# Cross-attention, linear state recurrence and four refinement steps with gating

A Trainium2 kernel in raw Bass, and a series of changes to it. Each change is traced through the code, then its result is given.

The kernel takes `G` tiles of `P` token rows through cross-attention, then through a residual, a layer norm and a scanned linear recurrence whose sums are spilled to `x2_d`. Four refinement steps in `Fori` loops then work on `th`, the last token of each batch row, while gate products run beside them and a gated tail writes the output. The five engines have separate instruction streams ordered only by semaphores, some of them running counts kept by `Count`. One tensor `mem` is cut into overlapping views, so `zst`, `zT` and `th` reuse columns of `x_in`, `xd` and `x1` from the tile phase. Feed-forward weights come in as pieces, some streamed each step through `ring` and some kept in `resident` slots.

## The inputs

The reference program's inputs, by name, type and shape:

~~~text
x: float32 [32, 32, 1024]
ctx_512: float32 [32, 257, 256]
L0_xattn_Wq: float32 [1024, 1024]
L0_xattn_Wkv_expand: float32 [2048, 256]
L0_xattn_Wout: float32 [1024, 1024]
L0_attn_nu_log: float32 [128]
L0_attn_theta_log: float32 [128]
L0_attn_B_re: float32 [128, 1024]
L0_attn_B_im: float32 [128, 1024]
L0_attn_C_re: float32 [1024, 128]
L0_attn_C_im: float32 [1024, 128]
L0_attn_D: float32 [1024]
L0_ffn_in_gamma: float32 [1024]
L0_ffn_in_beta: float32 [1024]
L0_ffn_agg_w: float32 [1024, 1024]
L0_ffn_agg_b: float32 [1024]
L0_ffn_pn_gamma: float32 [1024]
L0_ffn_pn_beta: float32 [1024]
L0_ffn_d1_w: float32 [1024, 4096]
L0_ffn_d1_b: float32 [4096]
L0_ffn_d2_w: float32 [4096, 1024]
L0_ffn_d2_b: float32 [1024]
L0_ffn_bc_w: float32 [1024, 1024]
L0_ffn_bc_b: float32 [1024]
L0_ffn_gate_w: float32 [1024, 1024]
L0_ffn_gate_b: float32 [1024]
L0_ffn_out_gamma: float32 [1024]
L0_ffn_out_beta: float32 [1024]
~~~

## The kernel

This version passes the check below. Parts that the changes do not touch are left out, as marked.

~~~python
from contextlib import ExitStack
import concourse.bass as bass
from concourse import mybir
F32 = mybir.dt.float32
I32 = mybir.dt.int32
ALU = mybir.AluOpType
ACT = mybir.ActivationFunctionType
AX = mybir.AxisListType
P = 128
BANK = 512
TWO_PI = 6.283185307179586
MASKED = -1.0e38
LN_EPS = 1e-5
FFN_EPS = 1e-6
class Count:
    def __init__(self, sem):
        self.sem, self.n, self.term = sem, 0, 0
    def one(self, instruction, by=1):
        instruction.then_inc(self.sem, by)
        self.n += by
        return self.term + self.n
    def enter(self, turn, per_turn):
        self.start, self.per_turn, self.term = self.n, per_turn, turn * per_turn
    def leave(self, turns):
        assert self.n - self.start == self.per_turn, (self.n - self.start, self.per_turn)
        self.n, self.term = self.start + turns * self.per_turn, 0
def build(nc, x, ctx_512, Wq, Wkv, Wout, nu_log, theta_log, B_re, B_im, C_re, C_im, Dskip,
          in_gamma, in_beta, agg_w, agg_b, pn_gamma, pn_beta, d1_w, d1_b, d2_w, d2_b,
          bc_w, bc_b, gate_w, gate_b, out_gamma, out_beta, out):
    NB, SQ, D = x.shape
    L = ctx_512.shape[2]
    HEADS = 16
    HD = D // HEADS
    KD, KL = D // P, L // P
    BT = P // SQ
    G = NB // BT
    NST = nu_log.shape[0]
    HID = d1_w.shape[1]
    NJ = 4
    W4 = D // NJ
    H4 = HID // NJ
    STEPS = 4
# ... lines 43 to 46 left out
    with ExitStack() as ctx:
        mem = ctx.enter_context(nc.sbuf_tensor("mem", [P, 53200], F32))
        ps = ctx.enter_context(nc.psum_tensor("ps", [P, 8 * BANK], F32))
        top = [0]
        def take(cols, at=None):
            lo = top[0] if at is None else at
            if at is None:
                top[0] += cols
            assert lo + cols <= 53200, lo + cols
            return mem[:, lo:lo + cols]
        def shaped(ap, **dims):
            return ap.rearrange("p (" + " ".join(dims) + ") -> p " + " ".join(dims), **dims)
        R_WQ = 0
        R_WKV = KD * D
        R_O = R_WKV + KL * 2 * D
        R_WO = R_O + G * D
        R_BC = R_WO + KD * D
        R_T = R_BC + 4 * D
# ... lines 65 to 79 left out
        R_U = top[0]
        x_in = take(D)
        xn = take(D)
        xnT = shaped(take(D), k=KD, t=P)
        raw_wo = take(D)
        scores = shaped(take(HEADS * SQ), h=HEADS, k=SQ)
        probs = take(HEADS * SQ)
        probsT = shaped(take(HEADS * P), h=HEADS, q=P)
        o_st = take(D, R_T)
        oT = shaped(take(D, R_T + D), k=KD, t=P)
        xd = take(D, R_U + D)
        x2 = take(D, R_U + 2 * D)
        xd_last = take(D, R_U + 3 * D)
        x1 = take(D, R_U + 4 * D)
        x1n = take(D, R_U + 5 * D)
        x1nT = shaped(take(D, R_U + 6 * D), k=KD, t=P)
        top[0] = R_U + 7 * D
        R_STATE = top[0]
        state = [shaped(take(2 * BT * 48), c=2, b=BT, t=48) for _ in range(2)]
        stmp = shaped(take(2 * P), c=2, b=BT, t=SQ)
        R_H = top[0]
        hT = shaped(take(2 * P), c=2, b=BT, t=SQ)
        R_SKIP = top[0]
        dskip = take(D)
        zst = take(D, R_U)
        zT = shaped(take(D, R_U + D), k=KD, t=P)
        hid = take(H4, R_T)
        hidT = shaped(take(H4, R_T + D), c=H4 // P, m=P)
        th = take(W4, R_U + 4 * D)
        thb = take(W4, R_U + 4 * D + W4)
        tn = take(W4, R_U + 4 * D + 2 * W4)
        bcast = shaped(take(D, R_U + 5 * D), j=NJ, n=W4)
# ... lines 112 to 131 left out
        SLOT = 2 * D
# ... lines 133 to 135 left out
        RING, RES = len(ring), len(resident)
        EARLY = 5
        D1P = 2 * KD
        D2P = HID // P // 2
        PIECES = D1P + D2P
# ... lines 141 to 163 left out
        x2_d = nc.dram_tensor("x2_spill", [G, P, D], F32, kind="Internal").ap()
        gate_d = nc.dram_tensor("gate_spill", [G, P, D], F32, kind="Internal").ap()
        def bank(i, cols=BANK):
            return ps[:, i * BANK:i * BANK + cols]
        TA, TB = bank(0), bank(1)
        def sem(name):
            return ctx.enter_context(nc.semaphore(name))
# ... lines 171 to 229 left out
        tz_ready = sem("tz_ready")
        fin_ready = sem("fin_ready")
        xd_half, bzero, tsum_ready = sem("xd_half"), sem("bzero"), sem("tsum_ready")
        zshift_ready, tz_used = sem("zshift_ready"), sem("tz_used")
        passed_dve, passed_pool, passed_pe = sem("passed_dve"), sem("passed_pool"), sem("passed_pe")
        out_done = sem("out_done")
        z_added, centred = sem("z_added"), sem("centred")
        block = ctx.enter_context(nc.Block())
        NA0 = NB0 = KD + 4
        PER_TILE = 3
        NB1 = NB0 + PER_TILE * G
        N_RING = PIECES - RES
        RESIDENT_Q = [1, 4, 7, 10, 12, 15, 18, 20, 23, 26, 28, 31]
        BC_DONE = 2 * (KD // 2) + STEPS * N_RING
        NB2 = NB1 + 2 * G
        AGG = KD // 2
        chunk_of = [(j, c) for j in range(NJ) for c in range(2)]
        def piece_source(q):
            if q < D1P:
                i, k = divmod(q, KD)
                return d1_w[k * P:(k + 1) * P, :].rearrange("p (j n) -> p j n", j=NJ)[:, :, i * BANK:(i + 1) * BANK]
            c, jp = divmod(q - D1P, 2)
            return d2_w.rearrange("(j c p) n -> p c j n", j=NJ, c=H4 // P)[:, c, 2 * jp:2 * jp + 2, :]
        def as_piece(slot, q):
            return shaped(slot, j=NJ, n=BANK) if q < D1P else shaped(slot, j=2, n=D)
        @block.sync
        def _(sp):
            def load_ctx(g):
                for j in range(BT):
                    sp.dma_start(ctx_in[32 * j:32 * j + SQ, :], ctx_512[g * BT + j, 0:SQ, :])\
                      .then_inc(ctx_loaded, 16)
            def load_prep(g):
                sp.dma_start(raw_wo, wo_t[g, :, :]).then_inc(wo_loaded, 16)
                for n, w in enumerate((C_re, C_im)):
                    sp.dma_start(raw_bc[:, n * P:(n + 1) * P], w[bass.ts(g, P), :]).then_inc(bc_loaded, 16)
                for n, w in enumerate((B_re, B_im)):
                    sp.dma_start(raw_bc[:, (2 + n) * P:(3 + n) * P], w[:, bass.ts(g, P)])\
                      .then_inc(bc_loaded, 16)
            sp.dma_start(x_in, x_t[0, :, :]).then_inc(x_loaded, 16)
            for n in range(KD + 4):
                s = n % 4
# ... lines 271 to 282 left out
            sp.wait_ge(xn_ready, 1)
            sp.dma_start(x_in, x_t[1, :, :]).then_inc(x_loaded, 16)
            sp.dma_start(dskip, Dskip[None, :].broadcast_to([P, D])).then_inc(dskip_loaded, 16)
            def next_tile(it):
                sp.wait_ge(a_free, NA0 + PER_TILE * it + PER_TILE)
                sp.wait_ge(b_free, NB0 + PER_TILE * it + PER_TILE)
                load_ctx(it + 1)
                load_prep(it + 1)
                sp.wait_ge(xn_ready, it + 2)
            with sp.Fori(0, G - 2) as it:
                next_tile(it)
                sp.dma_start(x_in, x_t[it + 2, :, :]).then_inc(x_loaded, 16)
            next_tile(G - 2)
            sp.dma_start(x_in, x_t[0, :, :]).then_inc(x_loaded, 16)
            for name, w in (("in_g", in_gamma), ("in_b", in_beta), ("agg_b", agg_b), ("pn_g", pn_gamma),
                            ("pn_b", pn_beta), ("d2_b", d2_b), ("bc_b", bc_b)):
                for j in range(NJ):
                    sp.dma_start(packed[name][32 * j:32 * j + 32, :],
                                 w[None, j * W4:(j + 1) * W4].broadcast_to([32, W4])).then_inc(par_loaded, 16)
            bc_v = bc_w.rearrange("(n j p) d -> n p j d", j=2, p=P)
            def store_x2(g):
                sp.wait_ge(c_read, 2 * g + 3)
                sp.dma_start(x2_d[g, :, :], x2).then_inc(x2_stored, 16)
            sp.wait_ge(y_read, 2)
            sp.dma_start(x_in, x_t[1, :, :]).then_inc(x_loaded, 16)
            with sp.Fori(2, G) as g:
                sp.wait_ge(y_read, 2 * g)
                sp.dma_start(x_in, x_t[g, :, :]).then_inc(x_loaded, 16)
                store_x2(g - 2)
            store_x2(G - 2)
            sp.wait_ge(ost_ready, G)
            def load_resident(r):
                sp.dma_start(as_piece(resident[r], RESIDENT_Q[r]), piece_source(RESIDENT_Q[r])).then_inc(res_late, 16)
            load_resident(EARLY + 1)
            load_resident(EARLY + 2)
            sp.wait_ge(y_full, 2 * G)
            sp.dma_start(gw, gate_w.rearrange("(k p) n -> p k n", p=P)).then_inc(gw_loaded, 16)
            load_resident(EARLY + 3)
            store_x2(G - 1)
            load_resident(EARLY + 4)
            sp.wait_ge(x2_stored, 16 * G)
            last = x2_d.rearrange("g (b s) d -> (g b) s d", s=SQ)
            for j in range(NJ):
                sp.dma_start(th[32 * j:32 * j + 32, :], last[:, SQ - 1, j * W4:(j + 1) * W4])\
                  .then_inc(th_loaded, 16)
            sp.wait_ge(xd_ready, G)
            sp.dma_start(gate_bias, gate_b[None, :].broadcast_to([P, D])).then_inc(gbias_loaded, 16)
            for j in range(NJ):
                sp.dma_start(d1_bias[32 * j:32 * j + 32, :],
                             d1_b[None, j * H4:(j + 1) * H4].broadcast_to([32, H4])).then_inc(gbias_loaded, 16)
            sp.wait_ge(zv_ready, 1)
            for r in (EARLY, RES - 2, RES - 1):
                load_resident(r)
            with sp.Fori(0, STEPS) as step:
                m = 0
                for q in range(PIECES):
                    if q in RESIDENT_Q:
                        continue
                    s = (AGG + m) % RING
                    sp.wait_ge(slot_used, N_RING * step + AGG + m - RING + 1)
                    sp.dma_start(as_piece(ring[s], q), piece_source(q)).then_inc(slot_in[s], 16)
                    m += 1
            for n in range(AGG):
                m = AGG + STEPS * N_RING + n
                sp.wait_ge(slot_used, m - RING + 1)
# ... lines 348 to 365 left out
        def _(pool):
            chain = Count(pool_chain)
            def then(instruction):
                pool.wait_ge(pool_chain, chain.one(instruction))
            def ones_where_zero(ap, base, pattern):
                return nc.gpsimd.affine_select(out=ap, in_=ap, compare_op=ALU.not_equal, fill=1.0, base=base,
                                               pattern=pattern, channel_multiplier=1)
# ... lines 373 to 386 left out
            nc.gpsimd.memset(group_mask, 0.0).then_inc(const_ready, 1)
            def power_of(dst, src, exponent):
                return nc.gpsimd.tensor_tensor(dst, src, exponent, ALU.pow)
            pool.wait_ge(var_ready, 1)
            power_of(rstd, veps, power).then_inc(rstd_ready, 1)
            pool.wait_ge(const_ready, 1)
            for j in range(NJ):
                then(nc.gpsimd.memset(group_mask[32 * j:32 * j + 32, j:j + 1], 1.0))
            then(nc.gpsimd.memset(same_row, 0.0))
            for m in range(1 - NJ, NJ - 1):
                then(ones_where_zero(same_row, 32 * m, [[-1, P]]))
            ones_where_zero(same_row, 32 * (NJ - 1), [[-1, P]]).then_inc(const_ready, 1)
            pool.wait_ge(ssm_pool, 1)
            power_of(gam, ssm[:, 12:13], half).then_inc(gam_ready, 1)
            with pool.Fori(1, G) as g:
                pool.wait_ge(var_ready, g + 1)
                power_of(rstd, veps, power).then_inc(rstd_ready, 1)
            def load_o(g):
                nc.gpsimd.tensor_copy(o_st, o_all[:, g, :]).then_inc(ost_ready, 1)
            def residual(g, xd=xd):
                pool.wait_ge(var_ready, G + g + 1)
                power_of(rstd, veps, power).then_inc(rstd_ready, 1)
                if xd is not xd_last:
                    pool.wait_ge(c_read, 2 * g + 1)
                pool.wait_ge(x1n_ready, g + 1)
                nc.gpsimd.tensor_tensor(xd, x1n, dskip, ALU.mult).then_inc(xd_half, 1)
                pool.wait_ge(xd_half, g + 1)
                nc.gpsimd.tensor_tensor(xd, xd, x1, ALU.add).then_inc(xd_ready, 1)
            pool.wait_ge(dskip_loaded, 16)
            pool.wait_ge(o_evac, 2)
            load_o(0)
            pool.wait_ge(b_full, NB1 + 1)
            load_o(1)
            residual(0)
            with pool.Fori(1, G - 1) as g:
                pool.wait_ge(b_full, NB1 + 2 * g)
                pool.wait_ge(o_evac, 2 * G)
                load_o(g + 1)
                residual(g)
            residual(G - 1, xd_last)
            pool.wait_ge(zv_ready, 1)
            power_of(zscale, vz, powers8).then_inc(zr_ready, 1)
            pool.wait_ge(c_full, 2 * G)
            then(nc.gpsimd.memset(spread, 0.0))
            for j in range(NJ):
                then(ones_where_zero(spread.rearrange("p g (q s) -> p g q s", q=BT), -32 * j,
                                     [[-BT, G], [-1, BT], [0, SQ]]))
            pool.wait_ge(var_ready, 2 * G + 1)
            power_of(rstd, veps, power).then_inc(rstd_ready, 1)
            pool.wait_ge(var_ready, 2 * G + 2)
            power_of(rstd, veps, power).then_inc(rstd_ready, 1)
            with pool.Fori(0, STEPS) as step:
                pool.wait_ge(var_ready, step + (2 * G + 3))
                power_of(rstd, veps, power).then_inc(rstd_ready, 1)
            pool.wait_ge(gate_stored, 16 * (G + 1))
            nc.gpsimd.memset(bcast, 0.0).then_inc(bzero, 1)
            def skipped(t):
                pool.wait_ge(tz_ready, t + 1)
                nc.gpsimd.tensor_tensor(x_back[:, t, :], x_back[:, t, :], t_beta, ALU.add).then_inc(skip_ready, 1)
            pool.wait_ge(tail_in, 32)
            for t in range(G):
                if t + 1 < G:
                    pool.wait_ge(bb_read, 2 * t + 4)
                    pool.wait_ge(tz_ready, t + 2)
                    nc.gpsimd.tensor_tensor(gate_back[:, t + 1, :], gate_back[:, t + 1, :], t_z[t + 1], ALU.add)\
                        .then_inc(z_added, 1)
                skipped(t)
                pool.wait_ge(var_ready, t + (2 * G + STEPS + 3))
                power_of(t_rstd[t % 2], t_rstd[t % 2], power).then_inc(rstd_ready, 1)
        @block.scalar
        def _(act):
            A = Count(a_free)
            qk, vv = Count(qk_evac), Count(v_evac)
            def copy(dst, src):
                return nc.scalar.activation(dst, src, ACT.Copy)
            def bank_a(dst, src=None):
                act.wait_ge(a_full, A.term + A.n + 1)
                A.one(copy(dst, shaped(TA, k=4, n=P) if src is None else src))
# ... lines 465 to 481 left out
            def transposed(g):
                bank_a(xnT[:, 0:4, :])
                bank_a(ctxT, shaped(TA[:, 0:L], k=KL, n=P))
            def projected(g):
                for dst in (qT, kT):
                    for f in range(2):
                        act.wait_ge(qk_full, qk.term + qk.n + 1)
                        qk.one(copy(dst[:, 4 * f:4 * f + 4, :], shaped(bank(2 + f), c=4, t=P)))
                    if dst is qT:
                        bank_a(woT[:, 4:8, bass.ts(g, P)])
                for n in range(2):
                    act.wait_ge(v_full, vv.term + vv.n + 1)
                    vv.one(copy(v[:, n * BANK:(n + 1) * BANK], bank(4 + n)))
            def exponentials(g):
                act.wait_ge(shifted_ready, g + 1)
                nc.scalar.activation(probs, scores.rearrange("p h k -> p (h k)"), ACT.Exp,
                                     scale=float(HD) ** -0.5).then_inc(exp_ready, 1)
# ... lines 499 to 513 left out
            for r in range(EARLY):
                act.dma_start(as_piece(resident[r], RESIDENT_Q[r]), piece_source(RESIDENT_Q[r])).then_inc(res_in, 16)
            agg_v = agg_w.rearrange("(n j p) d -> n p j d", j=2, p=P)
            for m in (3, 0):
# ... lines 518 to 523 left out
            def bu(g):
                act.wait_ge(bu_full, g + 1)
                for c in range(2):
                    last = nc.scalar.activation(state[0][:, c, :, 16:16 + SQ],
                                                shaped(bank(6)[:, c * P:(c + 1) * P], b=BT, t=SQ),
                                                ACT.Copy, scale=gam)
                last.then_inc(bu_evac, 1)
            act.wait_ge(gam_ready, 1)
            act.sem_inc(bu_evac, 1)
# ... lines 533 to 544 left out
            def z_tile(dst, src, t):
                at = slice(t, t + 1) if isinstance(t, int) else bass.ds(t, 1)
                return nc.scalar.activation(dst, src, ACT.Identity, scale=zscale[:, at], bias=zshift[:, at])
            def z_load(t, transposed_before):
                act.wait_ge(b_full, transposed_before)
                act.dma_start(zst, x2_d[t, :, :]).then_inc(zx_loaded, 16)
            def z_norm(t):
                act.wait_ge(zx_loaded, 16 * t + 16)
                z_tile(zst, zst, t).then_inc(z_ready, 1)
            def gate_store(t):
                act.wait_ge(g_read, 2 * t + 4)
                act.dma_start(gate_d[t, :, :], gate_out).then_inc(gate_stored, 16)
            def before_hidden(step):
                bank_a(zT[:, 0:4, :])
                z_load(2 * step + 1, NB2 + 3 * step + 1)
                bank_a(tT, shaped(TA[:, 0:2 * P], c=2, m=P))
                z_norm(2 * step + 1)
                bank_a(zT[:, 0:4, :])
                gate_store(2 * step)
            def hidden(step, more):
                if more:
                    z_load(2 * step + 2, NB2 + 3 * step + 2)
                for i in range(2):
                    act.wait_ge(hsum_ready, 2 * step + i + 1)
                    part = hid[:, i * BANK:(i + 1) * BANK]
                    nc.scalar.activation(part, part, ACT.Gelu).then_inc(hid_ready, 1)
                bank_a(hidT[:, 0:4, :])
                if more:
                    z_norm(2 * step + 2)
                gate_store(2 * step + 1)
            act.wait_ge(x2_stored, 16 * G)
            z_load(0, NB2)
            act.wait_ge(zshift_ready, 1)
            z_norm(0)
            bank_a(tT, shaped(TA[:, 0:2 * P], c=2, m=P))
            before_hidden(0)
            with act.Fori(0, STEPS - 1) as step:
                A.enter(step, 4)
                hidden(step, True)
                before_hidden(step + 1)
                A.leave(STEPS - 1)
            hidden(STEPS - 1, False)
            bank_a(tT, shaped(TA[:, 0:2 * P], c=2, m=P))
            def sigmoid_and_z(t):
                act.wait_ge(back_in[t % 2], 32 * (t // 2 + 1))
                nc.scalar.activation(gate_back[:, t, :], gate_back[:, t, :], ACT.Sigmoid).then_inc(sig_ready, 1)
                z_tile(t_z[t], x_back[:, t, :], t).then_inc(tz_ready, 1)
            act.wait_ge(g_read, 2 * G + 2)
# ... lines 593 to 595 left out
        def _(dve):
            chain = Count(dve_chain)
            B = Count(b_free)
            def then(instruction):
                dve.wait_ge(dve_chain, chain.one(instruction))
            def bank_b(dst, src=None):
                dve.wait_ge(b_full, B.term + B.n + 1)
                B.one(nc.vector.tensor_copy(dst, shaped(TB, k=4, n=P) if src is None else src))
            def settled():
                dve.sem_inc(passed_dve, 1)
            def moments(src, eps):
                for i in range(2):
                    ins = nc.vector.bn_stats(s6[:, i, :], src[:, i * BANK:(i + 1) * BANK])
                    chain.one(ins) if i == 0 else then(ins)
                settled()
                then(nc.vector.bn_aggr(mv, s6))
                nc.vector.tensor_scalar_add(veps, mv[:, 1:2], eps).then_inc(var_ready, 1)
            def norm(dst, src, n):
                dve.wait_ge(rstd_ready, n + 1)
                return nc.vector.tensor_scalar(dst, src, mv[:, 0:1], rstd, ALU.subtract, ALU.mult)
            def layer_norm(g):
                dve.wait_ge(x_loaded, 16 * g + 16)
                moments(x_in, LN_EPS)
                norm(xn, x_in, g).then_inc(xn_ready, 1)
            layer_norm(0)
            col = [ssm[:, i:i + 1] for i in range(20)]
# ... lines 622 to 666 left out
            def prepared_o(g):
                bank_b(woT[:, 0:4, bass.ts(g, P)])
            def prepared_bc(g):
                dve.wait_ge(b_full, B.term + B.n + 1)
                nc.vector.tensor_copy(cT[:, 0, bass.ts(g, P)], TB[:, 0:P])
                nc.vector.tensor_scalar_mul(cT[:, 1, bass.ts(g, P)], TB[:, P:2 * P], -1.0)
                B.one(nc.vector.tensor_copy(bT[:, :, g, :], shaped(TB[:, 2 * P:4 * P], c=2, n=P)))
            def softmax(g):
# ... lines 675 to 686 left out
                for j in range(BT):
                    r = slice(32 * j, 32 * j + 32)
                    last = nc.vector.transpose(probsT[r, :, 32 * j:32 * j + SQ], probs[r, :])
                last.then_inc(pT_ready, 1)
            def attention_out(g):
                for n in range(2):
                    dve.wait_ge(o_full, 2 * g + n + 1)
                    tt(o_all[:, g, n * BANK:(n + 1) * BANK], bank(4 + n), ri[:, 8 * n:8 * n + 8, None].broadcast_to([P, 8, HD]), ALU.mult)\
                        .then_inc(o_evac, 1)
# ... lines 696 to 702 left out
            dve.sem_inc(s_read, 1)
            def attend(it, more):
                bank_b(xnT[:, 4:8, :])
                softmax(it)
                prepared_o(it + 1)
                if more:
                    layer_norm(it + 2)
                attention_out(it)
                prepared_bc(it + 1)
# ... lines 712 to 718 left out
            def residual(g, n, meanwhile=None):
                h = slice(n * BANK, (n + 1) * BANK)
                if n == 0:
                    dve.wait_ge(x_loaded, 16 * g + 16 * (G + 1))
                dve.wait_ge(y_full, 2 * g + n + 1)
                tt(x1[:, h], x_in[:, h], bank(2 + n), ALU.add).then_inc(y_read, 1)
                dve.wait_ge(y_read, 2 * g + n + 1)
                settled()
                ins = nc.vector.bn_stats(s6[:, n, :], x1[:, h])
                if n == 0:
                    chain.one(ins)
                    return
                then(ins)
                settled()
                then(nc.vector.bn_aggr(mv, s6))
                nc.vector.tensor_scalar_add(veps, mv[:, 1:2], LN_EPS).then_inc(var_ready, 1)
                if meanwhile:
                    meanwhile()
                norm(x1n, x1, G + g).then_inc(x1n_ready, 1)
            def recurrence(g, before=()):
                dve.wait_ge(bu_evac, g + 2)
                for l in range(5):
                    if l in before:
                        before[l]()
                    s, src, dst = 2 ** l, state[l % 2], state[(l + 1) % 2]
                    a, b, nb = (apow[:, l, i:i + 1] for i in range(3))
                    now, old = slice(16, 16 + SQ), slice(16 - s, 16 - s + SQ)
                    to = dst[:, :, :, now] if l < 4 else hT
                    then(stt(stmp.rearrange("p c b t -> p (c b) t"),
                             src.rearrange("p c b t -> p (c b) t")[:, :, old], a,
                             src.rearrange("p c b t -> p (c b) t")[:, :, now], ALU.mult, ALU.add))
                    chain.one(stt(to[:, 0], src[:, 1, :, old], nb, stmp[:, 0], ALU.mult, ALU.add))
                    ins = stt(to[:, 1], src[:, 0, :, old], b, stmp[:, 1], ALU.mult, ALU.add)
                    then(ins) if l < 4 else ins.then_inc(h_ready, 1)
            def add_states(g, first, more, xd=xd, at=4):
                dve.wait_ge(xd_ready, g + 1)
                if not first:
                    dve.wait_ge(x2_stored, 16 * g)
                for n in range(2):
                    h = slice(n * BANK, (n + 1) * BANK)
                    dve.wait_ge(c_full, 2 * g + n + 1)
                    tt(x2[:, h], xd[:, h], bank(at + n), ALU.add).then_inc(c_read, 1)
                if more:
                    bank_b(oT[:, 4:8, :])
                dve.wait_ge(c_read, 2 * g + 3)
                settled()
                for i in range(2):
                    ins = nc.vector.bn_stats(s6x[:, i, :], x2[:, i * BANK:(i + 1) * BANK])
                    chain.one(ins) if i == 0 else then(ins)
                settled()
                then(nc.vector.bn_aggr(mvx, s6x))
                chain.one(nc.vector.tensor_copy(mvz[:, g, :], mvx))
            dve.sem_inc(c_read, 1)
            residual(0, 0)
            attention_out(G - 1)
            residual(0, 1, lambda: bank_b(oT[:, 4:8, :]))
            def turn(g, first, more):
                bank_b(x1nT[:, 4:8, :])
                dve.wait_ge(xd_ready, g)
                residual(g, 0)
                recurrence(g - 1)
                residual(g, 1)
                add_states(g - 1, first, more)
            turn(1, True, True)
            with dve.Fori(2, G - 1) as g:
                B.enter(g - 2, 2), chain.enter(g - 2, 21)
                turn(g, False, True)
                B.leave(G - 3), chain.leave(G - 3)
            bank_b(x1nT[:, 4:8, :])
            dve.wait_ge(xd_ready, G - 1)
            residual(G - 1, 0)
            residual(G - 1, 1)
            recurrence(G - 2, {1: lambda: bank_b(x1nT[:, 4:8, :])})
            recurrence(G - 1, {4: lambda: dve.wait_ge(c_full, 2 * G - 2)})
            add_states(G - 2, False, False)
            add_states(G - 1, False, False, xd_last, 2)
            dve.wait_ge(dve_chain, chain.n)
            ts(vz, mvz[:, :, 1], LN_EPS, None, ALU.add).then_inc(zv_ready, 1)
            dve.wait_ge(zr_ready, 1)
            then(tt(zshift, mvz[:, :, 0], zscale, ALU.mult))
            ts(zshift, zshift, -1.0, None, ALU.mult).then_inc(zshift_ready, 1)
            st_n, p_n = Count(st_in), Count(p_read)
            def packed_norm(dst, src, eps, n, meanwhile=None):
                then(nc.vector.bn_stats(s6f, src))
                st_n.one(tt(s24, s6f[:, None, :].broadcast_to([P, NJ, 6]),
                            group_mask[:, :, None].broadcast_to([P, NJ, 6]), ALU.mult))
                if meanwhile:
                    meanwhile()
                dve.wait_ge(st_full, st_n.term + st_n.n)
                settled()
                then(nc.vector.bn_aggr(mv, bank(7)[:, 0:24]))
                nc.vector.tensor_scalar_add(veps, mv[:, 1:2], eps).then_inc(var_ready, 1)
                then(norm(dst, src, n))
            dve.wait_ge(par_loaded, 16 * 7 * NJ)
            dve.wait_ge(th_loaded, 16 * NJ)
            dve.wait_ge(const_ready, 2)
            packed_norm(tn, th, LN_EPS, 2 * G)
            packed_norm(thb, tn, FFN_EPS, 2 * G + 1)
            then(tt(thb, thb, packed["in_g"], ALU.mult))
            tt(tn, thb, packed["in_b"], ALU.add).then_inc(tn_ready, 1)
            dve.wait_ge(slot_used, AGG)
            then(tt(th, bank(6)[:, 0:W4], packed["agg_b"], ALU.add))
            dve.wait_ge(gbias_loaded, 16 * (1 + NJ))
            dve.sem_inc(g_read, 2)
            dve.sem_inc(gate_stored, 16)
            def gate_sum(t, n):
                h = slice(n * BANK, (n + 1) * BANK)
                dve.wait_ge(g_full, 2 * t + n + 1)
                if n == 0:
                    dve.wait_ge(gate_stored, 16 * t + 16)
                tt(gate_out[:, h], bank(4 + n), gate_bias[:, h], ALU.add).then_inc(g_read, 1)
            def hidden_sum(step, i):
                h = slice(i * BANK, (i + 1) * BANK)
                dve.wait_ge(hp_full, 2 * step + i + 1)
                tt(hid[:, h], bank(2 + i), d1_bias[:, h], ALU.add).then_inc(hsum_ready, 1)
            with dve.Fori(0, STEPS) as step:
                B.enter(step, 3), chain.enter(step, 6), st_n.enter(step, 1)
                packed_norm(tn, th, FFN_EPS, step + 2 * G + 2, lambda: bank_b(zT[:, 4:8, :]))
                then(tt(tn, tn, packed["pn_g"], ALU.mult))
                tt(tn, tn, packed["pn_b"], ALU.add).then_inc(tn_ready, 1)
# ... lines 839 to 849 left out
                B.leave(STEPS), chain.leave(STEPS), st_n.leave(STEPS)
            nc.vector.tensor_copy(tn, th).then_inc(tn_ready, 1)
            dve.wait_ge(slot_used, BC_DONE)
            dve.wait_ge(bzero, 1)
            for j in range(NJ):
                r = slice(32 * j, 32 * j + 32)
                last = tt(bcast[r, j, :], bank(6)[r, 0:W4], packed["bc_b"][r, :], ALU.add)
            last.then_inc(bc_ready, 1)
            def gated(t):
                dve.wait_ge(sig_ready, t + 1)
                for n in range(2):
                    h = slice(n * BANK, (n + 1) * BANK)
                    dve.wait_ge(bb_full, 2 * t + n + 1)
                    tt(gate_back[:, t, h], bank(2 + 2 * (t % 2) + n), gate_back[:, t, h], ALU.mult).then_inc(bb_read, 1)
            def finish(t):
                dve.wait_ge(rstd_ready, t + (2 * G + STEPS + 3))
                dve.wait_ge(skip_ready, t + 1)
                dve.wait_ge(centred, t + 1)
                stt(x_back[:, t, :], gate_back[:, t, :], t_rstd[t % 2], x_back[:, t, :], ALU.mult, ALU.add)\
                    .then_inc(fin_ready, 1)
            dve.wait_ge(tail_in, 32)
            gated(0)
            for t in range(G):
# ... lines 873 to 887 left out
                if t >= 2:
                    dve.wait_ge(fin_ready, t - 1)
                nc.vector.tensor_scalar_add(t_rstd[e], t_mv[e][:, 1:2], FFN_EPS).then_inc(var_ready, 1)
                stt(total, total, t_mv[e][:, 0:1], t_gamma, ALU.subtract, ALU.mult).then_inc(centred, 1)
                if t >= 1:
# ... lines 893 to 895 left out
        def _(pe):
            A, B = Count(a_full), Count(b_full)
            def four(fulls, free, dst, blocks):
                if not (isinstance(fulls.term, int) and fulls.term + fulls.n == 0):
                    pe.wait_ge(free, fulls.term + fulls.n)
                for i, b in enumerate(blocks):
                    last = nc.tensor.transpose(dst[:, i * P:(i + 1) * P], b, ident)
                fulls.one(last)
            def bank_a(*blocks):
                four(A, a_free, TA, blocks)
            def bank_b(*blocks):
                four(B, b_free, TB, blocks)
            def cols(ap, *ks):
                return [ap[:, k * P:(k + 1) * P] for k in ks]
            def product(dst, lhsTs, rhss):
                for k, (l, r) in enumerate(zip(lhsTs, rhss)):
                    last = nc.tensor.matmul(dst, l, r, start=(k == 0), stop=(k == len(lhsTs) - 1))
                return last
# ... lines 914 to 925 left out
            def transposes(g):
                pe.wait_ge(xn_ready, g + 1)
                bank_a(*cols(xn, 0, 1, 2, 3))
                bank_b(*cols(xn, 4, 5, 6, 7))
                pe.wait_ge(ctx_loaded, 16 * BT * g + 16 * BT)
                bank_a(*cols(ctx_in, 0, 1))
            def prepare_bc(g):
                pe.wait_ge(bc_loaded, 64 * g + 64)
                bank_b(*cols(raw_bc, 0, 1, 2, 3))
            def heads_product(f, w, acts, ks):
                for c in range(4 * f, 4 * f + 4):
                    last = product(bank(2 + f)[:, (c % 4) * P:(c % 4 + 1) * P],
                                   [w[:, k, c * P:(c + 1) * P] for k in range(ks)],
                                   [acts[:, k, :] for k in range(ks)])
                last.then_inc(qk_full, 1)
            def queries(g, first):
                pe.wait_ge(a_free, A.term + A.n)
                pe.wait_ge(b_free, B.term + B.n)
                for f in range(2):
                    if not first:
                        pe.wait_ge(qk_evac, 4 * g - 1 + f)
                    heads_product(f, wqT, xnT, KD)
                    if f == 0:
                        pe.wait_ge(wo_loaded, 16 * g + 16)
                        bank_b(*cols(raw_wo, 0, 1, 2, 3))
                bank_a(*cols(raw_wo, 4, 5, 6, 7))
            def keys(g):
                for f in range(2):
                    pe.wait_ge(qk_evac, 4 * g + f + 1)
                    heads_product(f, wkvT, ctxT, KL)
            def values(g, first):
                for n in range(2):
                    if not first:
                        pe.wait_ge(o_evac, 2 * g - 1 + n)
                    product(bank(4 + n), [ctxT[:, k, :] for k in range(KL)],
                            [wkvT[:, k, D + n * BANK:D + (n + 1) * BANK] for k in range(KL)]).then_inc(v_full, 1)
            def score(g):
# ... lines 963 to 965 left out
                for c in range(KD):
                    for e in range(2):
                        for j in range(BT):
                            r, t = slice(64 * e, 64 * e + HD), slice(32 * j, 32 * j + SQ)
                            last = nc.tensor.matmul(bank(6 + e)[t, c * SQ:(c + 1) * SQ], qT[r, c, t], kT[r, c, t],
                                                    start=True, stop=True)
                last.then_inc(s_full, 1)
            def weighted(g):
                pe.wait_ge(pT_ready, g + 1)
                pe.wait_ge(v_evac, 2 * g + 2)
                for n in range(2):
                    for h in range(8 * n, 8 * n + 8):
                        last = nc.tensor.matmul(bank(4 + n)[:, (h % 8) * HD:(h % 8 + 1) * HD], probsT[:, h, :],
                                                v[:, h * HD:(h + 1) * HD], start=True, stop=True)
                    last.then_inc(o_full, 1)
            transposes(0)
            queries(0, True)
# ... lines 983 to 995 left out
            def load_o(g):
                pe.wait_ge(ost_ready, g + 1)
                bank_a(*cols(o_st, 0, 1, 2, 3))
                bank_b(*cols(o_st, 4, 5, 6, 7))
            def project(g, n, first=False):
                if not first:
                    pe.wait_ge(y_read, 2 * g - 1 + n)
                product(bank(2 + n), [oT[:, k, :] for k in range(KD)],
                        [woT[:, k, n * BANK:(n + 1) * BANK] for k in range(KD)]).then_inc(y_full, 1)
            def transpose_x1n(g):
                pe.wait_ge(x1n_ready, g + 1)
                bank_a(*cols(x1n, 0, 1, 2, 3))
                bank_b(*cols(x1n, 4, 5, 6, 7))
            def inputs(g):
                pe.wait_ge(bu_evac, g + 1)
                pe.wait_ge(a_free, A.term + A.n)
                pe.wait_ge(b_free, B.term + B.n)
                for c in range(2):
                    last = product(bank(6)[:, c * P:(c + 1) * P], [bT[:, c, k, :] for k in range(KD)],
                                   [x1nT[:, k, :] for k in range(KD)])
                last.then_inc(bu_full, 1)
            def outputs(g, first, at=4):
                pe.wait_ge(h_ready, g + 1)
                for n in range(2):
                    if not first:
                        pe.wait_ge(c_read, 2 * g + n)
                    product(bank(at + n), [hT[:, c].rearrange("p b t -> p (b t)") for c in range(2)],
                            [cT[:, c, n * BANK:(n + 1) * BANK] for c in range(2)]).then_inc(c_full, 1)
            score(G - 1)
            load_o(0)
# ... lines 1026 to 1039 left out
            def turn(g):
                transpose_x1n(g - 1)
                project(g, 0)
                inputs(g - 1)
                project(g, 1)
                outputs(g - 1, False)
                load_o(g + 1)
# ... lines 1047 to 1056 left out
            outputs(G - 2, False)
            pe.wait_ge(y_read, 2 * G)
            outputs(G - 1, True, 2)
            pe.wait_ge(const_ready, 2)
            fills = [Count(s) for s in slot_in]
            used = Count(slot_used)
            def stats(n):
                pe.wait_ge(st_in, n)
                nc.tensor.matmul(bank(7)[:, 0:24], same_row, small[:, 107:131], start=True, stop=True)\
                    .then_inc(st_full, 1)
            def transposed_thought(n):
                pe.wait_ge(tn_ready, n)
                bank_a(*cols(tn, 0, 1))
            def streamed(s):
                fills[s].n += 16
                pe.wait_ge(slot_in[s], fills[s].term + fills[s].n)
# ... lines 1073 to 1089 left out
            rows_product(0)
            pe.wait_ge(res_in, 16 * EARLY)
            pe.wait_ge(gw_loaded, 16)
            def z_transposes(t):
                pe.wait_ge(z_ready, t + 1)
                bank_a(*cols(zst, 0, 1, 2, 3))
                bank_b(*cols(zst, 4, 5, 6, 7))
            def gate_product(t, u):
                n, k = divmod(u, KD)
                if k == 0:
                    pe.wait_ge(g_read, 2 * t + n + 1)
                last = nc.tensor.matmul(bank(4 + n), zT[:, k, :], gw[:, k, n * BANK:(n + 1) * BANK],
                                        start=(k == 0), stop=(k == KD - 1))
                if k == KD - 1:
                    last.then_inc(g_full, 1)
            def gates(t, lo, hi):
                for u in range(lo, hi):
                    gate_product(t, u)
            def next_piece(q, m):
                if q in RESIDENT_Q:
                    return as_piece(resident[RESIDENT_Q.index(q)], q), m
                streamed((AGG + m) % RING)
                return as_piece(ring[(AGG + m) % RING], q), m + 1
            with pe.Fori(0, STEPS) as step:
# ... lines 1114 to 1125 left out
                for q in range(D1P):
                    i, k = divmod(q, KD)
                    if q == RESIDENT_Q[EARLY]:
                        pe.wait_ge(res_late, 16 * (RES - EARLY))
                    piece, m = next_piece(q, m)
                    for j in range(NJ):
# ... lines 1132 to 1134 left out
                    if k == KD - 1:
                        last.then_inc(hp_full, 1)
                    else:
                        used.one(last) if q not in RESIDENT_Q else None
# ... lines 1139 to 1155 left out
                for q in range(D1P, PIECES):
# ... lines 1157 to 1167 left out
                    if q == PIECES - 1:
                        last.then_inc(p_full, 1)
                    elif q not in RESIDENT_Q:
                        used.one(last)
# ... lines 1172 to 1188 left out
_INS = ["x", "ctx_512", "L0_xattn_Wq", "L0_xattn_Wkv_expand", "L0_xattn_Wout", "L0_attn_nu_log",
# ... lines 1190 to 1193 left out
def kernel(**inputs):
# ... lines 1195 to 1200 left out
    for name in _INS:
        a = _np.ascontiguousarray(inputs[name])
        arrays[f"in_{name}_dram"] = a
        args.append(nc.dram_tensor(f"in_{name}_dram", a.shape, _mybir.dt.from_np(a.dtype), kind="ExternalInput").ap())
    shape = inputs["x"].shape
    args.append(nc.dram_tensor("out_0_dram", shape, _mybir.dt.float32, kind="ExternalOutput").ap())
# ... lines 1207 to 1210 left out
~~~

## The check

Each version is built for the chip and then run in the instruction-level simulator with its race detector on. The run must end, and the outputs must be finite and agree with the reference within bounds. A version can fail by a data race (a PSUM bank conflict among them), a semaphore race, a deadlock, NaN or inf, wrong values, a read of memory that it has not written, or a refusal by the build. The simulator fills memory that was never written with NaN and refuses most reads of bytes that still belong to an earlier tile.

## Change 1, to the kernel above

This one passes the check and is taken as given; some later changes start from it.

~~~diff
--- before.py
+++ after.py
@@ -90,6 +90,7 @@
         xd = take(D, R_U + D)
         x2 = take(D, R_U + 2 * D)
         xd_last = take(D, R_U + 3 * D)
+        x2_last = x_in
         x1 = take(D, R_U + 4 * D)
         x1n = take(D, R_U + 5 * D)
         x1nT = shaped(take(D, R_U + 6 * D), k=KD, t=P)
@@ -239,7 +240,7 @@
         PER_TILE = 3
         NB1 = NB0 + PER_TILE * G
         N_RING = PIECES - RES
-        RESIDENT_Q = [1, 4, 7, 10, 12, 15, 18, 20, 23, 26, 28, 31]
+        RESIDENT_Q = [1, 4, 7, 10, 12, 15, 18, 20, 22, 24, 28, 31]
         BC_DONE = 2 * (KD // 2) + STEPS * N_RING
         NB2 = NB1 + 2 * G
         AGG = KD // 2
@@ -300,32 +301,41 @@
                     sp.dma_start(packed[name][32 * j:32 * j + 32, :],
                                  w[None, j * W4:(j + 1) * W4].broadcast_to([32, W4])).then_inc(par_loaded, 16)
             bc_v = bc_w.rearrange("(n j p) d -> n p j d", j=2, p=P)
-            def store_x2(g):
+            def store_x2(g, x2=x2):
                 sp.wait_ge(c_read, 2 * g + 3)
                 sp.dma_start(x2_d[g, :, :], x2).then_inc(x2_stored, 16)
-            sp.wait_ge(y_read, 2)
-            sp.dma_start(x_in, x_t[1, :, :]).then_inc(x_loaded, 16)
-            with sp.Fori(2, G) as g:
+            def next_x(g):
                 sp.wait_ge(y_read, 2 * g)
                 sp.dma_start(x_in, x_t[g, :, :]).then_inc(x_loaded, 16)
-                store_x2(g - 2)
-            store_x2(G - 2)
-            sp.wait_ge(ost_ready, G)
             def load_resident(r):
                 sp.dma_start(as_piece(resident[r], RESIDENT_Q[r]), piece_source(RESIDENT_Q[r])).then_inc(res_late, 16)
-            load_resident(EARLY + 1)
-            load_resident(EARLY + 2)
+            next_x(1)
+            d2_v = d2_w.rearrange("(j c p) n -> p c j n", j=NJ, c=H4 // P)
+            with sp.Fori(1, G // 2) as i:
+                next_x(2 * i)
+                store_x2(2 * i - 2)
+                next_x(2 * i + 1)
+                store_x2(2 * i - 1)
+                sp.wait_ge(ost_ready, 2 * i)
+                sp.dma_start(shaped(mem[:, bass.ds(i * SLOT + (R_O - SLOT), SLOT)], j=2, n=D),
+                             d2_v[:, bass.ds(i, 1), 0:2, :].rearrange("p c j n -> p (c j) n")).then_inc(res_late, 16)
+            sp.wait_ge(ost_ready, G)
+            load_resident(EARLY + 4)
             sp.wait_ge(y_full, 2 * G)
             sp.dma_start(gw, gate_w.rearrange("(k p) n -> p k n", p=P)).then_inc(gw_loaded, 16)
-            load_resident(EARLY + 3)
-            store_x2(G - 1)
-            load_resident(EARLY + 4)
-            sp.wait_ge(x2_stored, 16 * G)
+            store_x2(G - 2)
             last = x2_d.rearrange("g (b s) d -> (g b) s d", s=SQ)
+            old = NB - BT
+            sp.wait_ge(xd_ready, G)
+            sp.wait_ge(x2_stored, 16 * (G - 1))
             for j in range(NJ):
-                sp.dma_start(th[32 * j:32 * j + 32, :], last[:, SQ - 1, j * W4:(j + 1) * W4])\
+                sp.dma_start(th[32 * j:32 * j + old, :], last[0:old, SQ - 1, j * W4:(j + 1) * W4])\
                   .then_inc(th_loaded, 16)
-            sp.wait_ge(xd_ready, G)
+            sp.wait_ge(c_read, 2 * G + 1)
+            for j in range(NJ):
+                sp.dma_start(th[32 * j + old:32 * j + 32, :], x2_last[SQ - 1::SQ, j * W4:(j + 1) * W4])\
+                  .then_inc(th_loaded, 16)
+            store_x2(G - 1, x2_last)
             sp.dma_start(gate_bias, gate_b[None, :].broadcast_to([P, D])).then_inc(gbias_loaded, 16)
             for j in range(NJ):
                 sp.dma_start(d1_bias[32 * j:32 * j + 32, :],
@@ -573,6 +583,7 @@
                     z_norm(2 * step + 2)
                 gate_store(2 * step + 1)
             act.wait_ge(x2_stored, 16 * G)
+            act.wait_ge(zv_ready, 1)
             z_load(0, NB2)
             act.wait_ge(zshift_ready, 1)
             z_norm(0)
@@ -750,9 +761,9 @@
                     chain.one(stt(to[:, 0], src[:, 1, :, old], nb, stmp[:, 0], ALU.mult, ALU.add))
                     ins = stt(to[:, 1], src[:, 0, :, old], b, stmp[:, 1], ALU.mult, ALU.add)
                     then(ins) if l < 4 else ins.then_inc(h_ready, 1)
-            def add_states(g, first, more, xd=xd, at=4):
+            def add_states(g, first, more, xd=xd, at=4, x2=x2):
                 dve.wait_ge(xd_ready, g + 1)
-                if not first:
+                if not first and x2 is not x2_last:
                     dve.wait_ge(x2_stored, 16 * g)
                 for n in range(2):
                     h = slice(n * BANK, (n + 1) * BANK)
@@ -791,7 +802,7 @@
             recurrence(G - 2, {1: lambda: bank_b(x1nT[:, 4:8, :])})
             recurrence(G - 1, {4: lambda: dve.wait_ge(c_full, 2 * G - 2)})
             add_states(G - 2, False, False)
-            add_states(G - 1, False, False, xd_last, 2)
+            add_states(G - 1, False, False, xd_last, 2, x2_last)
             dve.wait_ge(dve_chain, chain.n)
             ts(vz, mvz[:, :, 1], LN_EPS, None, ALU.add).then_inc(zv_ready, 1)
             dve.wait_ge(zr_ready, 1)
@@ -810,7 +821,7 @@
                 nc.vector.tensor_scalar_add(veps, mv[:, 1:2], eps).then_inc(var_ready, 1)
                 then(norm(dst, src, n))
             dve.wait_ge(par_loaded, 16 * 7 * NJ)
-            dve.wait_ge(th_loaded, 16 * NJ)
+            dve.wait_ge(th_loaded, 32 * NJ)
             dve.wait_ge(const_ready, 2)
             packed_norm(tn, th, LN_EPS, 2 * G)
             packed_norm(thb, tn, FFN_EPS, 2 * G + 1)
~~~

## Change 2, on top of change 1

This one passes the check and is taken as given; some later changes start from it.

~~~diff
--- before.py
+++ after.py
@@ -90,7 +90,7 @@
         xd = take(D, R_U + D)
         x2 = take(D, R_U + 2 * D)
         xd_last = take(D, R_U + 3 * D)
-        x2_last = x_in
+        x2_last = xd
         x1 = take(D, R_U + 4 * D)
         x1n = take(D, R_U + 5 * D)
         x1nT = shaped(take(D, R_U + 6 * D), k=KD, t=P)
@@ -323,26 +323,31 @@
             load_resident(EARLY + 4)
             sp.wait_ge(y_full, 2 * G)
             sp.dma_start(gw, gate_w.rearrange("(k p) n -> p k n", p=P)).then_inc(gw_loaded, 16)
-            store_x2(G - 2)
             last = x2_d.rearrange("g (b s) d -> (g b) s d", s=SQ)
-            old = NB - BT
+            old = NB - 2 * BT
             sp.wait_ge(xd_ready, G)
-            sp.wait_ge(x2_stored, 16 * (G - 1))
+            sp.wait_ge(x2_stored, 16 * (G - 2))
             for j in range(NJ):
                 sp.dma_start(th[32 * j:32 * j + old, :], last[0:old, SQ - 1, j * W4:(j + 1) * W4])\
                   .then_inc(th_loaded, 16)
-            sp.wait_ge(c_read, 2 * G + 1)
-            for j in range(NJ):
-                sp.dma_start(th[32 * j + old:32 * j + 32, :], x2_last[SQ - 1::SQ, j * W4:(j + 1) * W4])\
-                  .then_inc(th_loaded, 16)
+            for g, tile in ((G - 2, x2), (G - 1, x2_last)):
+                sp.wait_ge(c_read, 2 * g + 3)
+                for j in range(NJ):
+                    sp.dma_start(th[32 * j + g * BT:32 * j + (g + 1) * BT, :],
+                                 tile[SQ - 1::SQ, j * W4:(j + 1) * W4]).then_inc(th_loaded, 16)
+            store_x2(G - 2)
             store_x2(G - 1, x2_last)
+            sp.wait_ge(c_full, 2 * G)
+            load_resident(RES - 2)
+            load_resident(RES - 1)
             sp.dma_start(gate_bias, gate_b[None, :].broadcast_to([P, D])).then_inc(gbias_loaded, 16)
             for j in range(NJ):
                 sp.dma_start(d1_bias[32 * j:32 * j + 32, :],
                              d1_b[None, j * H4:(j + 1) * H4].broadcast_to([32, H4])).then_inc(gbias_loaded, 16)
             sp.wait_ge(zv_ready, 1)
-            for r in (EARLY, RES - 2, RES - 1):
-                load_resident(r)
+            sp.wait_ge(th_loaded, 48 * NJ)
+            sp.wait_ge(x2_stored, 16 * G)
+            load_resident(EARLY)
             with sp.Fori(0, STEPS) as step:
                 m = 0
                 for q in range(PIECES):
@@ -436,15 +441,15 @@
             residual(G - 1, xd_last)
             pool.wait_ge(zv_ready, 1)
             power_of(zscale, vz, powers8).then_inc(zr_ready, 1)
+            pool.wait_ge(var_ready, 2 * G + 1)
+            power_of(rstd, veps, power).then_inc(rstd_ready, 1)
+            pool.wait_ge(var_ready, 2 * G + 2)
+            power_of(rstd, veps, power).then_inc(rstd_ready, 1)
             pool.wait_ge(c_full, 2 * G)
             then(nc.gpsimd.memset(spread, 0.0))
             for j in range(NJ):
                 then(ones_where_zero(spread.rearrange("p g (q s) -> p g q s", q=BT), -32 * j,
                                      [[-BT, G], [-1, BT], [0, SQ]]))
-            pool.wait_ge(var_ready, 2 * G + 1)
-            power_of(rstd, veps, power).then_inc(rstd_ready, 1)
-            pool.wait_ge(var_ready, 2 * G + 2)
-            power_of(rstd, veps, power).then_inc(rstd_ready, 1)
             with pool.Fori(0, STEPS) as step:
                 pool.wait_ge(var_ready, step + (2 * G + 3))
                 power_of(rstd, veps, power).then_inc(rstd_ready, 1)
@@ -583,7 +588,6 @@
                     z_norm(2 * step + 2)
                 gate_store(2 * step + 1)
             act.wait_ge(x2_stored, 16 * G)
-            act.wait_ge(zv_ready, 1)
             z_load(0, NB2)
             act.wait_ge(zshift_ready, 1)
             z_norm(0)
@@ -821,7 +825,7 @@
                 nc.vector.tensor_scalar_add(veps, mv[:, 1:2], eps).then_inc(var_ready, 1)
                 then(norm(dst, src, n))
             dve.wait_ge(par_loaded, 16 * 7 * NJ)
-            dve.wait_ge(th_loaded, 32 * NJ)
+            dve.wait_ge(th_loaded, 48 * NJ)
             dve.wait_ge(const_ready, 2)
             packed_norm(tn, th, LN_EPS, 2 * G)
             packed_norm(thb, tn, FFN_EPS, 2 * G + 1)
@@ -830,6 +834,7 @@
             dve.wait_ge(slot_used, AGG)
             then(tt(th, bank(6)[:, 0:W4], packed["agg_b"], ALU.add))
             dve.wait_ge(gbias_loaded, 16 * (1 + NJ))
+            dve.wait_ge(x2_stored, 16 * G)
             dve.sem_inc(g_read, 2)
             dve.sem_inc(gate_stored, 16)
             def gate_sum(t, n):
~~~

## Change 3, on top of change 1

~~~diff
--- before.py
+++ after.py
@@ -336,13 +336,15 @@
                 sp.dma_start(th[32 * j + old:32 * j + 32, :], x2_last[SQ - 1::SQ, j * W4:(j + 1) * W4])\
                   .then_inc(th_loaded, 16)
             store_x2(G - 1, x2_last)
+            sp.wait_ge(c_full, 2 * G)
+            load_resident(RES - 2)
+            load_resident(RES - 1)
             sp.dma_start(gate_bias, gate_b[None, :].broadcast_to([P, D])).then_inc(gbias_loaded, 16)
             for j in range(NJ):
                 sp.dma_start(d1_bias[32 * j:32 * j + 32, :],
                              d1_b[None, j * H4:(j + 1) * H4].broadcast_to([32, H4])).then_inc(gbias_loaded, 16)
             sp.wait_ge(zv_ready, 1)
-            for r in (EARLY, RES - 2, RES - 1):
-                load_resident(r)
+            load_resident(EARLY)
             with sp.Fori(0, STEPS) as step:
                 m = 0
                 for q in range(PIECES):
~~~

The change issues `load_resident(RES - 2)` and `load_resident(RES - 1)` after a wait for `c_full` at `2 * G`, leaving only resident `EARLY` behind `zv_ready`. Two things are to be checked: whether the last access to those two residents' columns is complete once `c_full` reaches `2 * G`, and whether the wait on `res_late` still covers all late residents in the new order.

`store_x2(G - 1, x2_last)` stands just before the new wait and itself waits for `c_read` at `2 * G + 1` = 17, one `sem_inc` and sixteen sums. The sixteenth sum waits for `c_full` at `2 * G`, so the new wait is already met and cannot block. That count is the last product of `outputs(G - 1, True, 2)`. It needed `h_ready`, hence `bu_evac` and the last `inputs` product, and matmuls complete in order, so `bT`, `x1nT`, `cT` and `hT` are read out. `ost_ready`, `y_full` and `xd_ready` closed the attention and Pool operands. Still running are statistics over `x_in`, its store and the filling of `th`; `zst` on those columns and `th` live through the steps beside the residents. The two slots are free.

`res_late` gets three loads from the `Fori`, then entry 9, then `RES - 2`, `RES - 1` and `EARLY`: seven of 16, or 112. PE waits for `16 * (RES - EARLY)` = 112 at `q` = 15, the first late piece it uses. The full total covers all seven in any order.

Verdict: it passes the check.

Result: the version passed the check.

## Change 4, on top of change 1

~~~diff
--- before.py
+++ after.py
@@ -821,7 +821,7 @@
                 nc.vector.tensor_scalar_add(veps, mv[:, 1:2], eps).then_inc(var_ready, 1)
                 then(norm(dst, src, n))
             dve.wait_ge(par_loaded, 16 * 7 * NJ)
-            dve.wait_ge(th_loaded, 32 * NJ)
+            dve.wait_ge(th_loaded, 16 * NJ)
             dve.wait_ge(const_ready, 2)
             packed_norm(tn, th, LN_EPS, 2 * G)
             packed_norm(thb, tn, FFN_EPS, 2 * G + 1)
~~~

The change lowers the vector engine's wait on `th_loaded` from `32 * NJ` to `16 * NJ` ahead of the first `packed_norm`. Two things are to be checked: whether every row of `th`, those copied from `x2_last` included, has landed when `packed_norm` reads it, and whether the `th` loads from `x_in` finish before `z_load(0)` writes `zst` there.

Eight transfers raise `th_loaded`, each by 16. Four carry rows 0 to 27 of each group of 32 from `x2_d`; four carry rows 28 to 31 from `x2_last`. Between the groups SP waits only for `c_read` at `2 * G + 1`, never for `th_loaded`, and DVE has raised `c_read` that far in `add_states` before it reaches its own wait. Both groups can therefore be in flight when DVE waits for `16 * NJ` = 64 out of 128.

The Trainium skill ("DMA: Bandwidth & Descriptors") states that an SP transfer on k engines has 16 - k written to its semaphore at once. The 28-row loads use 14 engines and the 4-row loads 4, so 4 · 2 + 4 · 12 = 56 arrives with no data landed. Eight engine completions then meet the wait. The count 64 names neither group, and `packed_norm(tn, th, ...)` reads all 128 rows of `th`.

The other place holds: `z_load(0)` waits for `x2_stored` at 128, whose last store is queued behind the `th` loads on SP, and for `zv_ready`. The wait on `th_loaded` is a semaphore race, harmful on a chip too.

Verdict: it fails with a semaphore race.

Result: the version failed with a semaphore race.

~~~text
SemaphoreRace: DVE (I-1750) waits for semaphore $173 th_loaded >= 64, which can be met by SP (I-277) (incremented it to 16), SP (I-278) (incremented it to 32), SP (I-279) (incremented it to 48), SP (I-280) (incremented it to 64) and also by SP (I-282) (incremented it to 80), SP (I-283) (incremented it to 96), SP (I-284) (incremented it to 112), SP (I-285) (incremented it to 128): on hardware the wait may pass after either.
~~~

## Change 5, on top of change 3

~~~diff
--- before.py
+++ after.py
@@ -804,7 +804,7 @@
             recurrence(G - 2, {1: lambda: bank_b(x1nT[:, 4:8, :])})
             recurrence(G - 1, {4: lambda: dve.wait_ge(c_full, 2 * G - 2)})
             add_states(G - 2, False, False)
-            add_states(G - 1, False, False, xd_last, 2, x2_last)
+            add_states(G - 1, False, False, xd_last, 2)
             dve.wait_ge(dve_chain, chain.n)
             ts(vz, mvz[:, :, 1], LN_EPS, None, ALU.add).then_inc(zv_ready, 1)
             dve.wait_ge(zr_ready, 1)
~~~

The change drops the `x2_last` argument from the final `add_states` call, so tile `G - 1`'s sums go to the default `x2`. Two things are to be checked: whether the buffer that the last `th` loads and `store_x2(G - 1, x2_last)` read holds those sums, and whether the `x2_stored` wait now taken in `add_states` can be met before `x2` is rewritten.

`add_states` takes `x2=x2` by default, the buffer at `R_U + 2 * D`, so the last call adds `xd_last` and banks 2 and 3 into `x2`. SP still reads `x2_last`, which is `x_in`, in four `th` loads and in `store_x2(G - 1, x2_last)`. The last write to `x_in` before those reads is `next_x(2 * i + 1)` at `i` = 3, the raw input tile `x_t[7]`; DVE only reads it, in `residual`. The buffer that SP reads does not hold the sums. `c_read` at 17 orders SP after the adds, but they went elsewhere.

With the default, `x2 is not x2_last` is true and DVE waits for `x2_stored` at `16 * g` = 112, seven stores. `store_x2(G - 2)` needs `c_read` at 15, reached by `add_states(G - 2, ...)`, and SP issues it before waiting for 17. The wait is met and nothing blocks.

So `x2_d[7]` and rows 28 to 31 of every group in `th` are filled with raw input without the attention and state terms, so the last four batch rows come out wrong.

Verdict: it gives wrong values.

Result: the version gave wrong values.

~~~text
output 0 (32, 32, 1024): relative error 2.319e-01 (under 2e-2 is asked for); farthest at (31, 14, 669): 2.346451759338379 for 13.812101364135742
~~~

## Change 6, on top of change 3

~~~diff
--- before.py
+++ after.py
@@ -240,7 +240,7 @@
         PER_TILE = 3
         NB1 = NB0 + PER_TILE * G
         N_RING = PIECES - RES
-        RESIDENT_Q = [1, 4, 7, 10, 12, 15, 18, 20, 22, 24, 28, 31]
+        RESIDENT_Q = [1, 4, 7, 10, 12, 15, 18, 20, 23, 26, 28, 31]
         BC_DONE = 2 * (KD // 2) + STEPS * N_RING
         NB2 = NB1 + 2 * G
         AGG = KD // 2
~~~

The change sets two entries of `RESIDENT_Q` from 22 and 24 to 23 and 26, leaving the load code as it is. Two things are to be checked: whether the piece that each turn of the `Fori` writes into `o_all`'s columns is the one `RESIDENT_Q` gives for that slot, and whether the loader and `next_piece` agree on the order of ring pieces.

The `Fori` source is `d2_v[:, bass.ds(i, 1), 0:2, :]`, always the pair `j` = 0, 1, and `i` runs over 1, 2, 3. In `piece_source` a piece has `c, jp = divmod(q - D1P, 2)` with `D1P` = 16, so the turns load pieces 18, 20 and 22. Entries 6 and 7 of `RESIDENT_Q` are 18 and 20. Entry 8 is now 23, which is `c` = 3, `jp` = 1, the pair `j` = 2, 3. The third turn fills that slot with rows from 384 and 1408 of `d2_w`, where 23 means rows from 2432 and 3456. Entry 9 is loaded by `load_resident(EARLY + 4)`, which reads the list and fetches 26 correctly.

The ring loader and `next_piece` both test `q in RESIDENT_Q` on the same list. Twelve entries leave 20 ring pieces either way; both now stream 22 and skip 23, so their slots and counts agree and nothing blocks or races.

For `q` = 23, PE takes `resident[8]` and multiplies by the weights of piece 22 in each of the four steps. The refined thoughts, and the outputs from them, are wrong.

Verdict: it gives wrong values.

Result: the version gave wrong values.

~~~text
output 0 (32, 32, 1024): relative error 7.422e-02 (under 2e-2 is asked for); farthest at (11, 1, 380): 0.2028670758008957 for 2.5472428798675537
~~~

## Change 7, on top of change 2

~~~diff
--- before.py
+++ after.py
@@ -587,11 +587,13 @@
                 if more:
                     z_norm(2 * step + 2)
                 gate_store(2 * step + 1)
-            act.wait_ge(x2_stored, 16 * G)
+            act.wait_ge(x2_stored, 16 * (G - 2))
+            act.wait_ge(y_read, 2 * G)
             z_load(0, NB2)
             act.wait_ge(zshift_ready, 1)
             z_norm(0)
             bank_a(tT, shaped(TA[:, 0:2 * P], c=2, m=P))
+            act.wait_ge(x2_stored, 16 * G)
             before_hidden(0)
             with act.Fori(0, STEPS - 1) as step:
                 A.enter(step, 4)
~~~

The change lets the scalar engine start `z_load(0)` after `x2_stored` reaches `16 * (G - 2)` and `y_read` reaches `2 * G`, and moves the full `x2_stored` wait to just before `before_hidden(0)`. Two things are to be checked: whether `x_in` has no remaining reader or pending load when `zst` is filled, and whether `zT` stays unwritten until `x2_last` is stored.

`zst` shares the columns of `x_in`, while `x2_last` is `xd` in the version this starts from. The readers of `x_in` in the last phase are the `tt` lines of `residual`, two per tile, each raising `y_read`, so `2 * G` = 16 means all have completed. The last load into `x_in`, tile 7, was awaited on `x_loaded` by the first of tile 7's reads, so none is pending. The source is ready as well: `x2_stored` at 96 is the first six stores, because SP itself waits for 96 before it issues `store_x2(G - 2)`. `z_load(0)` reads a finished `x2_d[0]` into free columns.

`zT` lies on `xd`. ACT first writes it in `before_hidden(0)`, now directly behind `act.wait_ge(x2_stored, 16 * G)`. The preceding `bank_a(tT, ...)` needs `tn_ready`, which DVE raises after `th_loaded` at `48 * NJ`, so the `th` reads of `x2_last` are over too. DVE writes the other half after its own waits for both semaphores. SP's stores wait for nothing that ACT does after `z_load(0)`, so the later wait is met.

Verdict: it passes the check.

Result: the version passed the check.

## Change 8, on top of change 2

~~~diff
--- before.py
+++ after.py
@@ -90,7 +90,7 @@
         xd = take(D, R_U + D)
         x2 = take(D, R_U + 2 * D)
         xd_last = take(D, R_U + 3 * D)
-        x2_last = xd
+        x2_last = x_in
         x1 = take(D, R_U + 4 * D)
         x1n = take(D, R_U + 5 * D)
         x1nT = shaped(take(D, R_U + 6 * D), k=KD, t=P)
@@ -588,6 +588,7 @@
                     z_norm(2 * step + 2)
                 gate_store(2 * step + 1)
             act.wait_ge(x2_stored, 16 * G)
+            act.wait_ge(zv_ready, 1)
             z_load(0, NB2)
             act.wait_ge(zshift_ready, 1)
             z_norm(0)
@@ -834,7 +835,6 @@
             dve.wait_ge(slot_used, AGG)
             then(tt(th, bank(6)[:, 0:W4], packed["agg_b"], ALU.add))
             dve.wait_ge(gbias_loaded, 16 * (1 + NJ))
-            dve.wait_ge(x2_stored, 16 * G)
             dve.sem_inc(g_read, 2)
             dve.sem_inc(gate_stored, 16)
             def gate_sum(t, n):
~~~

The change returns `x2_last` to `x_in`, adds a scalar-engine wait on `zv_ready` before `z_load(0)`, and removes the vector engine's wait on `x2_stored`. Two things are to be checked: whether the `th` loads, the store and the statistics finish reading `x_in` before `zst` overwrites it, and whether later vector writes to `zT` and `gate_out` touch nothing a pending store reads.

`x2_last` and `zst` both lie at `R_U`. The readers of `x2_last` are two `bn_stats`, four `th` loads of 4 rows and `store_x2(G - 1, x2_last)`. ACT waits for `zv_ready`, which DVE raises after `dve.wait_ge(dve_chain, chain.n)`, so the statistics are over, and for `x2_stored` at 128, all eight stores. The `th` loads precede the stores on SP's queue, and a 128-row store uses all 16 engines. The Trainium skill ("DMA: Bandwidth & Descriptors") states that on one engine's queue a completed later descriptor means earlier ones have finished reading. `z_load(0)` overwrites nothing still read.

`zT` starts at `R_U + D`, while the two last stores read `R_U` and `R_U + 2 * D`. DVE's first write of `zT`, inside the first `packed_norm` of its `Fori`, waits for `b_full` from `z_transposes`. That waits for `z_ready`, which ACT raises in `z_norm(0)`, behind its `x2_stored` wait. `gate_sum` writes `gate_out` after `g_full`, from products over that same `zT`. Both writes therefore follow the completion of all eight stores, without DVE's own wait.

Verdict: it passes the check.

Result: the version passed the check.
